# A change to a kernel

A Trainium2 kernel in raw Bass. Each change is traced through the code before it is run; then its result is given, and at the end why.

## The inputs

The reference program's inputs, by name, type and shape:

~~~text
r_dense_features: float32 [2048, 128]
ids: int32 [2048, 26]
tbl_0: float32 [12500, 128]
tbl_1: float32 [12500, 128]
tbl_2: float32 [1250, 128]
tbl_3: float32 [125000, 128]
tbl_4: float32 [1000, 128]
tbl_5: float32 [1000, 128]
tbl_6: float32 [1000, 128]
tbl_7: float32 [1250, 128]
tbl_8: float32 [1000, 128]
tbl_9: float32 [1000, 128]
tbl_10: float32 [1000, 128]
tbl_11: float32 [1000, 128]
tbl_12: float32 [1250, 128]
tbl_13: float32 [12500, 128]
tbl_14: float32 [1000, 128]
tbl_15: float32 [1250, 128]
tbl_16: float32 [1000, 128]
tbl_17: float32 [1250, 128]
tbl_18: float32 [1000, 128]
tbl_19: float32 [1000, 128]
tbl_20: float32 [12500, 128]
tbl_21: float32 [1000, 128]
tbl_22: float32 [12500, 128]
tbl_23: float32 [1250, 128]
tbl_24: float32 [12500, 128]
tbl_25: float32 [1250, 128]
W_top1: float32 [479, 512]
b_top1: float32 [512]
W_top2: float32 [512, 256]
b_top2: float32 [256]
W_top3: float32 [256, 1]
~~~

## The kernel

This version passes the check below.

~~~python
from contextlib import ExitStack
import concourse.bass as bass
from concourse import mybir
F32 = mybir.dt.float32
F32R = mybir.dt.float32r
U32 = mybir.dt.uint32
I32 = mybir.dt.int32
ACT = mybir.ActivationFunctionType
ALU = mybir.AluOpType
P = 128
NT = 26
NF = NT + 1
OH = 8
NX = NF - OH
SLOT = 32
S = P // SLOT
Q = P // S
TPP = 2
CW = TPP * P
STEPS = 8
GQ = TPP * Q // STEPS
TG = 4
NTG = -(-NX // TG)
NK = (NF - 1) // 2
WRAP = NF + NK
NOWRAP = NF - NK
KT = 3
FPK = NF // KT
KP = FPK * NK
assert OH == STEPS
SCHEDULE = []
for _k in range(STEPS):
    _tl, _at = divmod(_k, STEPS // TPP)
    SCHEDULE.append(("pick", _k))
    if _at == STEPS // TPP - 1:
        SCHEDULE += [("turn", _tl, 1), ("turn", _tl, 2)]
    SCHEDULE.append(("dots", _k))
    if _at == STEPS // TPP - 2:
        SCHEDULE += [("turn", _tl, 0)]
    if _at == STEPS // TPP - 1:
        SCHEDULE += [("turn", _tl, j) for j in range(3, NTG)]
    if _k == STEPS // 2 - 1:
        SCHEDULE.append(("mlp",))
INFLOW = [w for w in SCHEDULE if w[0] in ("pick", "turn")]
TP = len(INFLOW)
LAST_TURN = [INFLOW.index(("turn", tl, NTG - 1)) for tl in range(TPP)]
assert TP % 2 == 0
def wait_above_zero(eng, sem, count):
    if not isinstance(count, int) or count > 0:
        eng.wait_ge(sem, count)
def dlrm_tower(nc, dense, dense_cols, ids, ids_rows, gathered, picked, w1_pairs, w1_dense, b1, w2, b2, w3, z_dram,
               out):
    B, D = dense.shape
    TILES = B // P
    NP = TILES // TPP
    N1 = w1_dense.shape[1]
    N2 = w2.shape[1]
    M1 = N1 // P
    M2 = N2 // P
    MLP = M1 + M2 + 1
    V = picked[0].shape[0]
    VC = 8
    VP = V // VC
    HALF = VC // 2
    RAW = 3
    assert D == P and V == VP * VC and VP <= P and NF * NK == NF * (NF - 1) // 2
    with ExitStack() as ctx:
        def sb(name, shape, dt=F32):
            return ctx.enter_context(nc.sbuf_tensor(name, shape, dt))
        def psum(name, shape):
            return ctx.enter_context(nc.psum_tensor(name, shape, F32))
        def sem(name):
            return ctx.enter_context(nc.semaphore(name))
        ident = sb("ident", [P, P])
        idx = sb("idx", [P, TPP, NT], U32)
        x = sb("x", [P, TPP, NX, D])
        table_hl = sb("table_hl", [P, OH, VC, 2, D], F32R)
        row_id = sb("row_id", [P, VC])
        ids_b = sb("ids_b", [P, OH, CW], I32)
        onehot = sb("onehot", [P, VC, CW], F32R)
        xt = sb("xt", [P, 2, CW, SLOT])
        zs = sb("zs", [P, 2, NF, TPP, Q])
        zt = sb("zt", [P, KT + 1, CW])
        w1_sb = sb("w1_sb", [P, KT + 1, N1])
        w2_sb = sb("w2_sb", [P, M1, N2])
        w3_sb = sb("w3_sb", [P, M2])
        b1_sb = sb("b1_sb", [P, M1])
        b2_sb = sb("b2_sb", [P, M2])
        h1 = sb("h1", [P, M1, CW])
        h2 = sb("h2", [P, M2, CW])
        y_sb = sb("y_sb", [1, 2, CW])
        raw = zs[:].rearrange("p o g t q -> p (o g t q)")[0:VP, 0:RAW * VC * D].rearrange("p (r n) -> p r n", r=RAW)
        ps_t = psum("ps_t", [P, 2, TG * P])
        ps_g = psum("ps_g", [P, 2, GQ, P])
        ps_m = psum("ps_m", [P, 2, 2 * CW])
        ident_zeroed = sem("ident_zeroed")
        ident_ready = sem("ident_ready")
        pad_zeroed = sem("pad_zeroed")
        row_id_ready = sem("row_id_ready")
        raw_loaded = [sem(f"raw_loaded{i}") for i in range(RAW)]
        high_ready = sem("high_ready")
        low_ready = sem("low_ready")
        weights_loaded = sem("weights_loaded")
        ids_b_loaded = [sem(f"ids_b_loaded{i}") for i in range(2)]
        idx_loaded = [sem(f"idx_loaded{i}") for i in range(TPP)]
        dense_loaded = [sem(f"dense_loaded{i}") for i in range(TPP)]
        x_loaded = [sem(f"x_loaded{i}") for i in range(TPP)]
        onehot_made = sem("onehot_made")
        onehot_used = sem("onehot_used")
        tp_ready = sem("tp_ready")
        tp_moved = sem("tp_moved")
        dots_ready = sem("dots_ready")
        dots_moved = sem("dots_moved")
        z_stored = sem("z_stored")
        zt_loaded = sem("zt_loaded")
        mlp_ready = sem("mlp_ready")
        mlp_moved = sem("mlp_moved")
        y_stored = sem("y_stored")
        y_free = sem("y_free")
        Z_DMAS = 3 * S
        GATHERS = NX - 1
        block = ctx.enter_context(nc.Block())
        @block.sync
        def _(sp):
            def turn_pairs(u):
                src = zs[:, bass.ds(u % 2, 1)].rearrange("p o g t q -> p (o g) (t q)")
                for s in range(S):
                    at = SLOT * s
                    dst = z_dram[0:NF * WRAP, s].rearrange("(f g) q -> f g q", f=NF)
                    sp.dma_start(dst[0:NOWRAP, 1:NF], src[at:at + NOWRAP, 1:NF]).then_inc(z_stored, 16)
                    sp.dma_start(dst[NOWRAP:NF, NOWRAP + 1:NF], src[at + NOWRAP:at + NF, NOWRAP + 1:NF])\
                        .then_inc(z_stored, 16)
                    sp.dma_start(dst[NOWRAP:NF, NF:WRAP], src[at + NOWRAP:at + NF, 0:NK]).then_inc(z_stored, 16)
            def load_pairs(u):
                for k in range(KT):
                    row = FPK * k * (WRAP + 1) + 1
                    rows = z_dram[row:row + FPK * (WRAP + 1)].rearrange("(f g) s q -> f g (s q)", f=FPK)
                    sp.dma_start(zt[0:KP, k, :], rows[:, 0:NK]).then_inc(zt_loaded, 16)
                sp.dma_start(zt[:, KT, :], dense_cols[bass.ds(u, 1)].rearrange("o d n -> (o d) n"))\
                    .then_inc(zt_loaded, 16)
            def store_y(u):
                sp.wait_ge(mlp_moved, (u + 1) * MLP)
                sp.nop(nofuse=True)
                sp.dma_start(out[bass.ds(u * CW, CW)].rearrange("(o b) -> o b", o=1),
                             y_sb[:, bass.ds(u % 2, 1)].rearrange("p o n -> p (o n)")).then_inc(y_stored, 16)
                sp.wait_ge(y_stored, (u + 1) * 16)
                sp.nop(nofuse=True)
                sp.sem_inc(y_free, 1)
            def pair(u, first=False):
                sp.wait_ge(dots_moved, (u + 1) * STEPS)
                sp.nop(nofuse=True)
                turn_pairs(u)
                sp.wait_ge(z_stored, (u + 1) * (16 * Z_DMAS))
                sp.nop(nofuse=True)
                if not first:
                    sp.wait_ge(mlp_moved, (u - 1) * MLP + M1)
                    sp.nop(nofuse=True)
                load_pairs(u)
                sp.wait_ge(zt_loaded, (u + 1) * (16 * (KT + 1)))
                sp.nop(nofuse=True)
                if not first:
                    store_y(u - 1)
            sp.sem_inc(y_free, 2)
            for k in range(OH):
                if k >= RAW:
                    sp.wait_ge(low_ready, k - RAW + 1)
                sp.dma_start(raw[:, k % RAW], picked[k].rearrange("(p c) d -> p (c d)", c=VC))\
                    .then_inc(raw_loaded[k % RAW], 16)
            sp.dma_start(w1_sb[0:KP, 0:KT], w1_pairs.rearrange("(k p) n -> p k n", k=KT)).then_inc(weights_loaded, 16)
            sp.dma_start(w1_sb[:, KT], w1_dense).then_inc(weights_loaded, 16)
            sp.dma_start(w2_sb[:], w2.rearrange("(k p) n -> p k n", p=P)).then_inc(weights_loaded, 16)
            with nc.allow_non_contiguous_dma(reason="a few hundred words, once"):
                sp.dma_start(w3_sb[:], w3.rearrange("(k p) o -> p (k o)", p=P)).then_inc(weights_loaded, 16)
                sp.dma_start(b1_sb[:], b1.rearrange("(k p) -> p k", p=P)).then_inc(weights_loaded, 16)
                sp.dma_start(b2_sb[:], b2.rearrange("(k p) -> p k", p=P)).then_inc(weights_loaded, 16)
            pair(0, first=True)
            with sp.Fori(1, NP) as u:
                pair(u)
            store_y(NP - 1)
        @block.gpsimd
        def _(pool):
            def gather(tl):
                for f in range(GATHERS):
                    pool.indirect_dma_start(
                        x[:, tl, 1 + f, :], None, gathered[f][1],
                        bass.IndirectOffsetOnAxis(ap=idx[:, tl, gathered[f][0]:gathered[f][0] + 1], axis=0))\
                        .then_inc(x_loaded[tl], 16)
            nc.gpsimd.iota(row_id[:], pattern=[[1, VC]], base=0, channel_multiplier=VC,
                           allow_small_or_imprecise_dtypes=True).then_inc(row_id_ready, 1)
            nc.gpsimd.memset(ident[:], 0.0).then_inc(ident_zeroed, 1)
            nc.gpsimd.memset(xt[:, :, :, NF:SLOT], 0.0).then_inc(pad_zeroed, 1)
            pool.wait_ge(ident_zeroed, 1)
            nc.gpsimd.affine_select(out=ident[:], in_=ident[:], compare_op=ALU.not_equal, fill=1.0, base=0,
                                    pattern=[[-1, P]], channel_multiplier=1).then_inc(ident_ready, 1)
            for tl in range(TPP):
                pool.wait_ge(idx_loaded[tl], 16)
                gather(tl)
            with pool.Fori(1, NP) as u:
                for tl in range(TPP):
                    pool.wait_ge(idx_loaded[tl], (u + 1) * 16)
                    pool.nop(nofuse=True)
                    pool.wait_ge(tp_ready, (u - 1) * TP + (LAST_TURN[tl] + 1))
                    pool.nop(nofuse=True)
                    gather(tl)
        @block.tensor
        def _(pe):
            def pick(v, k, at):
                wait_above_zero(pe, tp_moved, v * TP + (at - 1))
                if isinstance(v, int) and v == 0:
                    pe.wait_ge(low_ready, k + 1)
                for c in range(VC):
                    if c % HALF == 0:
                        pe.wait_ge(onehot_made, v * (2 * OH) + (2 * k + c // HALF + 1))
                    for part in (1, 0):
                        mm = nc.tensor.matmul(ps_t[:, at % 2, 0:CW], table_hl[0:VP, k, c, part, :], onehot[0:VP, c, :],
                                              start=(c == 0 and part == 1), stop=(c == VC - 1 and part == 0))
                    if c == HALF - 1:
                        mm.then_inc(onehot_used, 1)
                mm.then_inc(tp_ready, 1)
            def turn(v, tl, j, at):
                if j == 0:
                    pe.wait_ge(dense_loaded[tl], (v + 1) * 16)
                    pe.wait_ge(x_loaded[tl], (v + 1) * (16 * GATHERS))
                wait_above_zero(pe, tp_moved, v * TP + (at - 1))
                fs = range(TG * j, min(TG * (j + 1), NX))
                for f in fs:
                    mm = nc.tensor.transpose(ps_t[:, at % 2, (f - fs[0]) * P:(f - fs[0] + 1) * P], x[:, tl, f, :],
                                             ident[:])
                mm.then_inc(tp_ready, 1)
            def dots(u, k, parity):
                if k == 0:
                    pe.wait_ge(tp_moved, (u + 1) * TP)
                wait_above_zero(pe, dots_moved, u * STEPS + (k - 1))
                for q in range(GQ):
                    a = (k * GQ + q) * S
                    mm = nc.tensor.matmul(ps_g[:, k % 2, q, 0:S * NF].rearrange("p (s f) -> p s f", s=S),
                                          xt[:, parity, a:a + S, :].rearrange("p s f -> p (s f)"),
                                          xt[:, parity, a:a + S, 0:NF], start=True, stop=True)
                mm.then_inc(dots_ready, 1)
            def mlp(u):
                pe.wait_ge(zt_loaded, (u + 1) * (16 * (KT + 1)))
                for m in range(M1):
                    wait_above_zero(pe, mlp_moved, u * MLP + max(m - 1, 0))
                    for k in range(KT + 1):
                        n = KP if k < KT else D
                        mm = nc.tensor.matmul(ps_m[:, m % 2, 0:CW], w1_sb[0:n, k, m * P:(m + 1) * P], zt[0:n, k, :],
                                              start=(k == 0), stop=(k == KT))
                    mm.then_inc(mlp_ready, 1)
                pe.wait_ge(mlp_moved, u * MLP + M1)
                for m in range(M2):
                    for k in range(M1):
                        mm = nc.tensor.matmul(ps_m[:, m % 2, 0:CW], w2_sb[:, k, m * P:(m + 1) * P], h1[:, k, :],
                                              start=(k == 0), stop=(k == M1 - 1))
                    mm.then_inc(mlp_ready, 1)
                pe.wait_ge(mlp_moved, u * MLP + (M1 + M2))
                for k in range(M2):
                    mm = nc.tensor.matmul(ps_m[0:1, 0, 0:CW], w3_sb[:, k:k + 1], h2[:, k, :],
                                          start=(k == 0), stop=(k == M2 - 1))
                mm.then_inc(mlp_ready, 1)
            def pair(u, parity, inflow=True, products=True, perceptron=True):
                at = 0
                for work in SCHEDULE:
                    if work[0] == "pick" and inflow:
                        pick(u + 1, work[1], at)
                        at += 1
                    elif work[0] == "turn" and inflow:
                        turn(u + 1, work[1], work[2], at)
                        at += 1
                    elif work[0] == "dots" and products:
                        dots(u, work[1], parity)
                    elif work[0] == "mlp" and perceptron:
                        mlp(u - 1)
            pe.wait_ge(ident_ready, 1)
            pe.wait_ge(pad_zeroed, 1)
            pair(-1, 1, products=False, perceptron=False)
            pe.wait_ge(weights_loaded, 16 * 6)
            pair(0, 0, perceptron=False)
            pair(1, 1)
            with pe.Fori(1, NP // 2 - 1) as i:
                pair(2 * i, 0)
                pair(2 * i + 1, 1)
            pair(NP - 2, 0)
            pair(NP - 1, 1, inflow=False, perceptron=False)
            mlp(NP - 2)
            mlp(NP - 1)
        @block.scalar
        def _(act):
            def load_tile(v, tl):
                t = v * TPP + tl
                act.dma_start(idx[:, tl, :],
                              ids.bitcast(U32).rearrange("(p t) f -> p t f", p=P)[:, bass.ds(t, 1)]
                              .rearrange("p o f -> p (o f)")).then_inc(idx_loaded[tl], 16)
                act.dma_start(x[:, tl, 0, :],
                              dense.rearrange("(p t) d -> p t d", p=P)[:, bass.ds(t, 1)]
                              .rearrange("p o d -> p (o d)")).then_inc(dense_loaded[tl], 16)
            def load_ids_b(v, h):
                ks = slice(h * OH // 2, (h + 1) * OH // 2)
                act.dma_start(ids_b[:, ks, :].rearrange("p k n -> p (k n)"),
                              ids_rows[bass.ds(v, 1), ks].rearrange("o k n -> o (k n)")
                              .to_broadcast([P, OH // 2 * CW])).then_inc(ids_b_loaded[h], 16)
            def move_features(v, work, at, parity, more):
                act.wait_ge(tp_ready, v * TP + (at + 1))
                if work[0] == "pick":
                    nc.scalar.copy(xt[:, parity, :, NX + work[1]], ps_t[:, at % 2, 0:CW]).then_inc(tp_moved, 1)
                    return
                tl, j = work[1:]
                n = min(TG, NX - TG * j)
                nc.scalar.copy(xt[:, parity, tl * P:(tl + 1) * P, TG * j:TG * j + n],
                               ps_t[:, at % 2, 0:n * P].rearrange("p (f b) -> p b f", f=n)).then_inc(tp_moved, 1)
                if j == NTG - 1 and more:
                    load_tile(v + 1, tl)
            def move_mlp(u, u_parity):
                for m in range(M1):
                    act.wait_ge(mlp_ready, u * MLP + (m + 1))
                    nc.scalar.activation(h1[:, m, :], ps_m[:, m % 2, 0:CW], ACT.Relu,
                                         bias=b1_sb[:, m:m + 1]).then_inc(mlp_moved, 1)
                for m in range(M2):
                    act.wait_ge(mlp_ready, u * MLP + (M1 + m + 1))
                    nc.scalar.activation(h2[:, m, :], ps_m[:, m % 2, 0:CW], ACT.Relu,
                                         bias=b2_sb[:, m:m + 1]).then_inc(mlp_moved, 1)
                act.wait_ge(mlp_ready, (u + 1) * MLP)
                act.wait_ge(y_free, u + 1)
                nc.scalar.copy(y_sb[:, u_parity, :], ps_m[0:1, 0, 0:CW]).then_inc(mlp_moved, 1)
            def pair(u, parity, perceptron=True, more=True):
                at = 0
                for work in SCHEDULE:
                    if work[0] in ("pick", "turn"):
                        if at == 0 and not (isinstance(u, int) and u < 1):
                            act.wait_ge(dots_moved, u * STEPS)
                        move_features(u + 1, work, at, parity, more)
                        at += 1
                    elif work[0] == "mlp" and perceptron:
                        move_mlp(u - 1, parity)
                    if work in (("pick", OH // 2 - 1), ("pick", OH - 1)) and more:
                        load_ids_b(u + 2, work[1] // (OH // 2))
            for tl in range(TPP):
                load_tile(0, tl)
            for h in range(2):
                load_ids_b(0, h)
            for k in range(OH):
                act.wait_ge(raw_loaded[k % RAW], 16 * (k // RAW + 1))
                nc.scalar.copy(table_hl[0:VP, k, :, 0, :], raw[:, k % RAW].rearrange("p (c d) -> p c d", c=VC))\
                    .then_inc(high_ready, 1)
            pair(-1, 0, perceptron=False)
            act.wait_ge(weights_loaded, 16 * 6)
            pair(0, 1, perceptron=False)
            pair(1, 0)
            with act.Fori(1, NP // 2 - 1) as i:
                pair(2 * i, 1)
                pair(2 * i + 1, 0)
            pair(NP - 2, 1, more=False)
            move_mlp(NP - 2, 0)
            move_mlp(NP - 1, 1)
        @block.vector
        def _(dve):
            def make_onehot(v, k):
                for c in range(VC):
                    if c == 0:
                        wait_above_zero(dve, onehot_used, v * OH + k)
                    elif c == HALF:
                        last_pick = INFLOW.index(("pick", (k - 1) % OH)) + 1
                        wait_above_zero(dve, tp_ready, v * TP + (last_pick if k > 0 else last_pick - TP))
                    last = nc.vector.tensor_scalar(onehot[0:VP, c, :], ids_b[0:VP, k, :],
                                                   row_id[0:VP, c:c + 1], None, ALU.is_equal)
                    if c % HALF == HALF - 1:
                        last.then_inc(onehot_made, 1)
            def move_dots(u, k, parity):
                dve.wait_ge(dots_ready, u * STEPS + (k + 1))
                if k == 0:
                    wait_above_zero(dve, z_stored, (u - 1) * (16 * Z_DMAS))
                tl, g = divmod(k, STEPS // TPP)
                for s in range(S):
                    rows = slice(SLOT * s, SLOT * s + NF)
                    last = nc.vector.tensor_copy(zs[rows, parity, :, tl, g * GQ:(g + 1) * GQ],
                                                 ps_g[rows, k % 2, :, s * NF:(s + 1) * NF]
                                                 .rearrange("p q g -> p g q"))
                last.then_inc(dots_moved, 1)
            def pair(u, parity, inflow=True, products=True):
                for k in range(STEPS + 1):
                    if k % (OH // 2) == 0 and k < STEPS and inflow:
                        dve.wait_ge(ids_b_loaded[k // (OH // 2)], (u + 2) * 16)
                    if k < STEPS and inflow:
                        make_onehot(u + 1, k)
                    if k >= 1 and products:
                        move_dots(u, k - 1, parity)
            dve.wait_ge(row_id_ready, 1)
            for k in range(OH):
                dve.wait_ge(high_ready, k + 1)
                nc.vector.tensor_tensor(out=table_hl[0:VP, k, :, 1, :],
                                        in0=raw[:, k % RAW].rearrange("p (c d) -> p c d", c=VC),
                                        in1=table_hl[0:VP, k, :, 0, :].bitcast(F32),
                                        op=ALU.subtract).then_inc(low_ready, 1)
            dve.wait_ge(low_ready, OH)
            pair(-1, 1, products=False)
            pair(0, 0)
            pair(1, 1)
            with dve.Fori(1, NP // 2 - 1) as i:
                pair(2 * i, 0)
                pair(2 * i + 1, 1)
            pair(NP - 2, 0)
            pair(NP - 1, 1, inflow=False)
def kernel(**inputs):
    import numpy as _np
    import concourse.bacc as _bacc
    from concourse import mybir as _mybir
    from concourse.bass_utils import run_bass_kernel_spmd as _run
    nc = _bacc.Bacc("TRN2", target_bir_lowering=False, num_devices=1)
    ids = _np.asarray(inputs["ids"])
    dense = _np.asarray(inputs["r_dense_features"])
    w1 = _np.asarray(inputs["W_top1"])
    B = ids.shape[0]
    tiles = B // P
    pairs = tiles // TPP
    rows = [inputs[f"tbl_{f}"].shape[0] for f in range(NT)]
    smallest = [f for f in range(NT) if rows[f] == min(rows)]
    picked = smallest[-OH:]
    gathered = [f for f in range(NT) if f not in picked]
    feature = [0] + [1 + t for t in gathered + picked]
    row = {}
    for i in range(NF):
        for j in range(i + 1, NF):
            row[i, j] = row[j, i] = len(row) // 2
    order = _np.array([row[feature[f], feature[(f + k) % NF]] for f in range(NF) for k in range(1, NK + 1)])
    given = {f"tbl_{f}": _np.asarray(inputs[f"tbl_{f}"]) for f in range(NT)}
    given.update({name: _np.asarray(inputs[name]) for name in ["b_top1", "W_top2", "b_top2", "W_top3"]})
    given["dense"] = dense
    given["ids"] = ids
    given["w1_pairs"] = w1[order]
    given["w1_dense"] = w1[len(row) // 2:]
    given["dense_cols"] = dense.reshape(Q, S, pairs, TPP, -1).transpose(2, 4, 1, 3, 0).reshape(pairs, -1, CW)
    given["ids_rows"] = ids[:, picked].reshape(P, pairs, TPP, OH).transpose(1, 3, 2, 0).reshape(pairs, OH, CW)
    arrays, a = {}, {}
    for name, value in given.items():
        value = _np.ascontiguousarray(value)
        arrays[f"in_{name}"] = value
        a[name] = nc.dram_tensor(f"in_{name}", value.shape, _mybir.dt.from_np(value.dtype), kind="ExternalInput").ap()
    z = nc.dram_tensor("z_scratch", (NF * (WRAP + 1) + 1, S, TPP * Q), _mybir.dt.float32, kind="Internal").ap()
    out = nc.dram_tensor("out_y", (B,), _mybir.dt.float32, kind="ExternalOutput").ap()
    dlrm_tower(nc, a["dense"], a["dense_cols"], a["ids"], a["ids_rows"], [(t, a[f"tbl_{t}"]) for t in gathered],
               [a[f"tbl_{t}"] for t in picked], a["w1_pairs"], a["w1_dense"], a["b_top1"], a["W_top2"],
               a["b_top2"], a["W_top3"], z, out)
    r = _run(nc, [arrays], core_ids=[0])
    y = r.results[0]["out_y"].reshape(pairs, S, TPP, Q)
    return _np.ascontiguousarray(y.transpose(3, 1, 0, 2)).reshape(B, 1)
~~~

## The check

Each version is built for the chip and then run in the instruction-level simulator with its race detector on. The run must end, and the outputs must be finite and agree with the reference within bounds. A version can fail by a data race, a semaphore race, a deadlock, NaN or inf, wrong values, a read of memory that it has not written, or a refusal by the build. The simulator fills memory that was never written with NaN and refuses most reads of bytes that still belong to an earlier tile.

## Change 1, to the kernel above

~~~diff
--- before.py
+++ after.py
@@ -14,6 +14,7 @@
 NX = NF - OH
 SLOT = 32
 S = P // SLOT
+SROWS = P - SLOT + NF
 Q = P // S
 TPP = 2
 CW = TPP * P
@@ -40,7 +41,11 @@
     if _at == STEPS // TPP - 1:
         SCHEDULE += [("turn", _tl, j) for j in range(3, NTG)]
     if _k == STEPS // 2 - 1:
-        SCHEDULE.append(("mlp",))
+        SCHEDULE.append(("mlp1",))
+    if _k == STEPS // 2:
+        SCHEDULE.append(("mlp2",))
+    if _k == STEPS // 2 + 1:
+        SCHEDULE.append(("mlp3",))
 INFLOW = [w for w in SCHEDULE if w[0] in ("pick", "turn")]
 TP = len(INFLOW)
 LAST_TURN = [INFLOW.index(("turn", tl, NTG - 1)) for tl in range(TPP)]
@@ -62,7 +67,6 @@
     VC = 8
     VP = V // VC
     HALF = VC // 2
-    RAW = 3
     assert D == P and V == VP * VC and VP <= P and NF * NK == NF * (NF - 1) // 2
     with ExitStack() as ctx:
         def sb(name, shape, dt=F32):
@@ -89,7 +93,7 @@
         h1 = sb("h1", [P, M1, CW])
         h2 = sb("h2", [P, M2, CW])
         y_sb = sb("y_sb", [1, 2, CW])
-        raw = zs[:].rearrange("p o g t q -> p (o g t q)")[0:VP, 0:RAW * VC * D].rearrange("p (r n) -> p r n", r=RAW)
+        raw = xt[0:VP, 1].rearrange("p b f -> p (b f)")[:, 0:OH * VC * D].rearrange("p (k n) -> p k n", k=OH)
         ps_t = psum("ps_t", [P, 2, TG * P])
         ps_g = psum("ps_g", [P, 2, GQ, P])
         ps_m = psum("ps_m", [P, 2, 2 * CW])
@@ -97,7 +101,7 @@
         ident_ready = sem("ident_ready")
         pad_zeroed = sem("pad_zeroed")
         row_id_ready = sem("row_id_ready")
-        raw_loaded = [sem(f"raw_loaded{i}") for i in range(RAW)]
+        raw_loaded = [sem(f"raw_loaded{i}") for i in range(OH)]
         high_ready = sem("high_ready")
         low_ready = sem("low_ready")
         weights_loaded = sem("weights_loaded")
@@ -110,7 +114,7 @@
         tp_ready = sem("tp_ready")
         tp_moved = sem("tp_moved")
         dots_ready = sem("dots_ready")
-        dots_moved = sem("dots_moved")
+        dots_moved = [sem(f"dots_moved{i}") for i in range(2)]
         z_stored = sem("z_stored")
         zt_loaded = sem("zt_loaded")
         mlp_ready = sem("mlp_ready")
@@ -147,8 +151,9 @@
                 sp.nop(nofuse=True)
                 sp.sem_inc(y_free, 1)
             def pair(u, first=False):
-                sp.wait_ge(dots_moved, (u + 1) * STEPS)
-                sp.nop(nofuse=True)
+                for moved in dots_moved:
+                    sp.wait_ge(moved, (u + 1) * STEPS)
+                    sp.nop(nofuse=True)
                 turn_pairs(u)
                 sp.wait_ge(z_stored, (u + 1) * (16 * Z_DMAS))
                 sp.nop(nofuse=True)
@@ -162,10 +167,7 @@
                     store_y(u - 1)
             sp.sem_inc(y_free, 2)
             for k in range(OH):
-                if k >= RAW:
-                    sp.wait_ge(low_ready, k - RAW + 1)
-                sp.dma_start(raw[:, k % RAW], picked[k].rearrange("(p c) d -> p (c d)", c=VC))\
-                    .then_inc(raw_loaded[k % RAW], 16)
+                sp.dma_start(raw[:, k], picked[k].rearrange("(p c) d -> p (c d)", c=VC)).then_inc(raw_loaded[k], 16)
             sp.dma_start(w1_sb[0:KP, 0:KT], w1_pairs.rearrange("(k p) n -> p k n", k=KT)).then_inc(weights_loaded, 16)
             sp.dma_start(w1_sb[:, KT], w1_dense).then_inc(weights_loaded, 16)
             sp.dma_start(w2_sb[:], w2.rearrange("(k p) n -> p k n", p=P)).then_inc(weights_loaded, 16)
@@ -188,7 +190,7 @@
             nc.gpsimd.iota(row_id[:], pattern=[[1, VC]], base=0, channel_multiplier=VC,
                            allow_small_or_imprecise_dtypes=True).then_inc(row_id_ready, 1)
             nc.gpsimd.memset(ident[:], 0.0).then_inc(ident_zeroed, 1)
-            nc.gpsimd.memset(xt[:, :, :, NF:SLOT], 0.0).then_inc(pad_zeroed, 1)
+            nc.gpsimd.memset(xt[:, 0, :, NF:SLOT], 0.0).then_inc(pad_zeroed, 1)
             pool.wait_ge(ident_zeroed, 1)
             nc.gpsimd.affine_select(out=ident[:], in_=ident[:], compare_op=ALU.not_equal, fill=1.0, base=0,
                                     pattern=[[-1, P]], channel_multiplier=1).then_inc(ident_ready, 1)
@@ -230,14 +232,15 @@
             def dots(u, k, parity):
                 if k == 0:
                     pe.wait_ge(tp_moved, (u + 1) * TP)
-                wait_above_zero(pe, dots_moved, u * STEPS + (k - 1))
+                for moved in dots_moved:
+                    wait_above_zero(pe, moved, u * STEPS + (k - 1))
                 for q in range(GQ):
                     a = (k * GQ + q) * S
-                    mm = nc.tensor.matmul(ps_g[:, k % 2, q, 0:S * NF].rearrange("p (s f) -> p s f", s=S),
-                                          xt[:, parity, a:a + S, :].rearrange("p s f -> p (s f)"),
+                    mm = nc.tensor.matmul(ps_g[0:SROWS, k % 2, q, 0:S * NF].rearrange("p (s f) -> p s f", s=S),
+                                          xt[:, parity, a:a + S, :].rearrange("p s f -> p (s f)")[:, 0:SROWS],
                                           xt[:, parity, a:a + S, 0:NF], start=True, stop=True)
                 mm.then_inc(dots_ready, 1)
-            def mlp(u):
+            def mlp1(u):
                 pe.wait_ge(zt_loaded, (u + 1) * (16 * (KT + 1)))
                 for m in range(M1):
                     wait_above_zero(pe, mlp_moved, u * MLP + max(m - 1, 0))
@@ -246,12 +249,14 @@
                         mm = nc.tensor.matmul(ps_m[:, m % 2, 0:CW], w1_sb[0:n, k, m * P:(m + 1) * P], zt[0:n, k, :],
                                               start=(k == 0), stop=(k == KT))
                     mm.then_inc(mlp_ready, 1)
+            def mlp2(u):
                 pe.wait_ge(mlp_moved, u * MLP + M1)
                 for m in range(M2):
                     for k in range(M1):
                         mm = nc.tensor.matmul(ps_m[:, m % 2, 0:CW], w2_sb[:, k, m * P:(m + 1) * P], h1[:, k, :],
                                               start=(k == 0), stop=(k == M1 - 1))
                     mm.then_inc(mlp_ready, 1)
+            def mlp3(u):
                 pe.wait_ge(mlp_moved, u * MLP + (M1 + M2))
                 for k in range(M2):
                     mm = nc.tensor.matmul(ps_m[0:1, 0, 0:CW], w3_sb[:, k:k + 1], h2[:, k, :],
@@ -268,11 +273,12 @@
                         at += 1
                     elif work[0] == "dots" and products:
                         dots(u, work[1], parity)
-                    elif work[0] == "mlp" and perceptron:
-                        mlp(u - 1)
+                    elif work[0] in mlp and perceptron:
+                        mlp[work[0]](u - 1)
+            mlp = {"mlp1": mlp1, "mlp2": mlp2, "mlp3": mlp3}
             pe.wait_ge(ident_ready, 1)
-            pe.wait_ge(pad_zeroed, 1)
             pair(-1, 1, products=False, perceptron=False)
+            pe.wait_ge(pad_zeroed, 2)
             pe.wait_ge(weights_loaded, 16 * 6)
             pair(0, 0, perceptron=False)
             pair(1, 1)
@@ -281,8 +287,10 @@
                 pair(2 * i + 1, 1)
             pair(NP - 2, 0)
             pair(NP - 1, 1, inflow=False, perceptron=False)
-            mlp(NP - 2)
-            mlp(NP - 1)
+            for u in (NP - 2, NP - 1):
+                mlp1(u)
+                mlp2(u)
+                mlp3(u)
         @block.scalar
         def _(act):
             def load_tile(v, tl):
@@ -309,51 +317,76 @@
                                ps_t[:, at % 2, 0:n * P].rearrange("p (f b) -> p b f", f=n)).then_inc(tp_moved, 1)
                 if j == NTG - 1 and more:
                     load_tile(v + 1, tl)
-            def move_mlp(u, u_parity):
+            def move_dots(u, k, parity):
+                act.wait_ge(dots_ready, u * STEPS + (k + 1))
+                if k == 0:
+                    wait_above_zero(act, z_stored, (u - 1) * (16 * Z_DMAS))
+                tl, g = divmod(k, STEPS // TPP)
+                for s in range(S // 2, S):
+                    rows = slice(SLOT * s, SLOT * s + NF)
+                    last = nc.scalar.copy(zs[rows, parity, :, tl, g * GQ:(g + 1) * GQ],
+                                          ps_g[rows, k % 2, :, s * NF:(s + 1) * NF].rearrange("p q g -> p g q"))
+                last.then_inc(dots_moved[1], 1)
+            def move_mlp1(u):
                 for m in range(M1):
                     act.wait_ge(mlp_ready, u * MLP + (m + 1))
                     nc.scalar.activation(h1[:, m, :], ps_m[:, m % 2, 0:CW], ACT.Relu,
                                          bias=b1_sb[:, m:m + 1]).then_inc(mlp_moved, 1)
+            def move_mlp2(u):
                 for m in range(M2):
                     act.wait_ge(mlp_ready, u * MLP + (M1 + m + 1))
                     nc.scalar.activation(h2[:, m, :], ps_m[:, m % 2, 0:CW], ACT.Relu,
                                          bias=b2_sb[:, m:m + 1]).then_inc(mlp_moved, 1)
+            def move_mlp3(u, parity):
                 act.wait_ge(mlp_ready, (u + 1) * MLP)
                 act.wait_ge(y_free, u + 1)
-                nc.scalar.copy(y_sb[:, u_parity, :], ps_m[0:1, 0, 0:CW]).then_inc(mlp_moved, 1)
-            def pair(u, parity, perceptron=True, more=True):
+                nc.scalar.copy(y_sb[:, parity, :], ps_m[0:1, 0, 0:CW]).then_inc(mlp_moved, 1)
+            def pair(u, parity, inflow=True, products=True, perceptron=True, more=True):
                 at = 0
                 for work in SCHEDULE:
-                    if work[0] in ("pick", "turn"):
+                    if work[0] in ("pick", "turn") and inflow:
                         if at == 0 and not (isinstance(u, int) and u < 1):
-                            act.wait_ge(dots_moved, u * STEPS)
-                        move_features(u + 1, work, at, parity, more)
+                            for moved in dots_moved:
+                                act.wait_ge(moved, u * STEPS)
+                        move_features(u + 1, work, at, 1 - parity, more)
                         at += 1
-                    elif work[0] == "mlp" and perceptron:
-                        move_mlp(u - 1, parity)
-                    if work in (("pick", OH // 2 - 1), ("pick", OH - 1)) and more:
-                        load_ids_b(u + 2, work[1] // (OH // 2))
+                        if work in (("pick", OH // 2 - 1), ("pick", OH - 1)) and more:
+                            load_ids_b(u + 2, work[1] // (OH // 2))
+                    elif work[0] == "dots" and products:
+                        move_dots(u, work[1], parity)
+                    elif work[0] == "mlp1" and perceptron:
+                        move_mlp1(u - 1)
+                    elif work[0] == "mlp2" and perceptron:
+                        move_mlp2(u - 1)
+                    elif work[0] == "mlp3" and perceptron:
+                        move_mlp3(u - 1, 1 - parity)
             for tl in range(TPP):
                 load_tile(0, tl)
             for h in range(2):
                 load_ids_b(0, h)
             for k in range(OH):
-                act.wait_ge(raw_loaded[k % RAW], 16 * (k // RAW + 1))
-                nc.scalar.copy(table_hl[0:VP, k, :, 0, :], raw[:, k % RAW].rearrange("p (c d) -> p c d", c=VC))\
+                act.wait_ge(raw_loaded[k], 16)
+                nc.scalar.copy(table_hl[0:VP, k, :, 0, :], raw[:, k].rearrange("p (c d) -> p c d", c=VC))\
                     .then_inc(high_ready, 1)
-            pair(-1, 0, perceptron=False)
+            pair(-1, 1, products=False, perceptron=False)
             act.wait_ge(weights_loaded, 16 * 6)
-            pair(0, 1, perceptron=False)
-            pair(1, 0)
+            act.wait_ge(low_ready, OH)
+            pair(0, 0, perceptron=False)
+            pair(1, 1)
             with act.Fori(1, NP // 2 - 1) as i:
-                pair(2 * i, 1)
-                pair(2 * i + 1, 0)
-            pair(NP - 2, 1, more=False)
-            move_mlp(NP - 2, 0)
-            move_mlp(NP - 1, 1)
+                pair(2 * i, 0)
+                pair(2 * i + 1, 1)
+            pair(NP - 2, 0, more=False)
+            pair(NP - 1, 1, inflow=False, perceptron=False)
+            for u, parity in ((NP - 2, 0), (NP - 1, 1)):
+                move_mlp1(u)
+                move_mlp2(u)
+                move_mlp3(u, parity)
         @block.vector
         def _(dve):
             def make_onehot(v, k):
+                if k % (OH // 2) == 0:
+                    dve.wait_ge(ids_b_loaded[k // (OH // 2)], (v + 1) * 16)
                 for c in range(VC):
                     if c == 0:
                         wait_above_zero(dve, onehot_used, v * OH + k)
@@ -369,36 +402,38 @@
                 if k == 0:
                     wait_above_zero(dve, z_stored, (u - 1) * (16 * Z_DMAS))
                 tl, g = divmod(k, STEPS // TPP)
-                for s in range(S):
+                for s in range(S // 2):
                     rows = slice(SLOT * s, SLOT * s + NF)
                     last = nc.vector.tensor_copy(zs[rows, parity, :, tl, g * GQ:(g + 1) * GQ],
                                                  ps_g[rows, k % 2, :, s * NF:(s + 1) * NF]
                                                  .rearrange("p q g -> p g q"))
-                last.then_inc(dots_moved, 1)
-            def pair(u, parity, inflow=True, products=True):
-                for k in range(STEPS + 1):
-                    if k % (OH // 2) == 0 and k < STEPS and inflow:
-                        dve.wait_ge(ids_b_loaded[k // (OH // 2)], (u + 2) * 16)
-                    if k < STEPS and inflow:
-                        make_onehot(u + 1, k)
-                    if k >= 1 and products:
-                        move_dots(u, k - 1, parity)
+                last.then_inc(dots_moved[0], 1)
+            def split(k):
+                dve.wait_ge(high_ready, k + 1)
+                nc.vector.tensor_tensor(out=table_hl[0:VP, k, :, 1, :],
+                                        in0=raw[:, k].rearrange("p (c d) -> p c d", c=VC),
+                                        in1=table_hl[0:VP, k, :, 0, :].bitcast(F32),
+                                        op=ALU.subtract).then_inc(low_ready, 1)
+            def pair(u, parity, inflow=True, more=True):
+                for k in range(STEPS):
+                    ahead, kk = divmod(k + 1, OH)
+                    if more if ahead else inflow:
+                        make_onehot(u + 1 + ahead, kk)
+                    move_dots(u, k, parity)
             dve.wait_ge(row_id_ready, 1)
             for k in range(OH):
-                dve.wait_ge(high_ready, k + 1)
-                nc.vector.tensor_tensor(out=table_hl[0:VP, k, :, 1, :],
-                                        in0=raw[:, k % RAW].rearrange("p (c d) -> p c d", c=VC),
-                                        in1=table_hl[0:VP, k, :, 0, :].bitcast(F32),
-                                        op=ALU.subtract).then_inc(low_ready, 1)
+                split(k)
+                make_onehot(0, k)
             dve.wait_ge(low_ready, OH)
-            pair(-1, 1, products=False)
+            nc.vector.memset(xt[:, 1, :, NF:SLOT], 0.0).then_inc(pad_zeroed, 1)
+            make_onehot(1, 0)
             pair(0, 0)
             pair(1, 1)
             with dve.Fori(1, NP // 2 - 1) as i:
                 pair(2 * i, 0)
                 pair(2 * i + 1, 1)
-            pair(NP - 2, 0)
-            pair(NP - 1, 1, inflow=False)
+            pair(NP - 2, 0, more=False)
+            pair(NP - 1, 1, inflow=False, more=False)
 def kernel(**inputs):
     import numpy as _np
     import concourse.bacc as _bacc
~~~

### Trace

1. Hunks in order.
- `SROWS = P - SLOT + NF` = 128-32+27 = 123.
- SCHEDULE: `mlp` becomes `mlp1`, `mlp2`, `mlp3` at k = 3, 4, 5.
- `RAW` goes; `raw` moves from `zs` to `xt[0:VP, 1]`, 8 slots; `raw_loaded` becomes 8 semaphores.
- `dots_moved` becomes two semaphores; SP, PE and ACT wait on both.
- SP raw loads lose the `low_ready` wait.
- Pool memset covers only `xt[:, 0]` pads; DVE memsets the `xt[:, 1]` pads; `pad_zeroed` wait is 2 and later.
- `dots` writes `ps_g[0:SROWS]`.
- PE and ACT perceptron functions are split; ACT gains `move_dots` for s = 2, 3; ACT parity now means the dots parity.
- DVE: `move_dots` for s = 0, 1; `split` interleaved with `make_onehot(0, k)`; one-hots run one step ahead.

2. Schedule by hand: p0 d0 p1 d1 p2 d2 t00 p3 t01 t02 d3 t03 t04 mlp1 p4 d4 mlp2 p5 d5 mlp3 p6 d6 t10 p7 t11 t12 d7 t13 t14. INFLOW has 8+10 = 18 items, unchanged, so `TP % 2 == 0` and `LAST_TURN` hold.

3. `raw` size: one partition of `xt[:, 1]` holds 256*32 = 8192 words; OH*VC*D = 8*8*128 = 8192. It fits exactly. No SBUF buffer grows.

4. Does anything touch `xt[:, 1]` while raw lives there? Pool now writes `xt[:, 0, :, NF:SLOT]` only. ACT in `pair(-1, 1)` passes `1 - parity` = 0, so it fills `xt[:, 0]`. Its first write to `xt[:, 1]` is in `pair(0, 0)`, after `act.wait_ge(low_ready, OH)`. Low counts 8 only after all eight subtracts, each of which waited `high_ready`, which waited `raw_loaded[k]`. The DVE memset follows `dve.wait_ge(low_ready, OH)`. The loads, both readers and the overwriters are thus chained by completion semaphores. The removed SP wait protected slot reuse, and no slot is reused.

5. Pads: dots(0) reads `xt[:, 0]` pads from Pool, dots(1) reads `xt[:, 1]` pads from DVE. `pe.wait_ge(pad_zeroed, 2)` stands before `pair(0, 0)`. Two engines increment that semaphore, so could the wait be met by differing increments? The total is exactly 2 and no wait at 1 remains, hence both are always needed. PE's `pair(-1)` has products off and reads no pad. The memset bytes 27..31 are disjoint from ACT's feature bytes 0..26.

6. `dots` with 123 stationary columns: the pads used are those of slots 0 to 2; slot 3 ends at 96+27 = 123. Readers take rows 0-26, 32-58, 64-90, 96-122, so every row read is written. Output and stationary counts agree.

7. ACT and DVE now both read `ps_g`, possibly the same bank in the same cycle. DVE takes partitions 0-58, quadrants 0 and 1; ACT takes 64-122, quadrants 2 and 3. The Trainium skill's PSUM page says that two engines on one bank collide per 32-partition quadrant, and that different quadrants ran clean. PE reuses a `k % 2` half (4 KiB, two banks) only after both semaphores reach u*8+(k-1), that is, after step k-2 is moved by both engines. For u=0, k=2 this is 1; for u=1, k=0 it is 7. Correct.

8. Operand legality of the new ACT copy: fp32 PSUM to fp32 SBUF, start partitions 64 and 96, shapes [27, 27, 8] on both sides. ScalarE may read PSUM, and the skill's advanced page allows one instruction to read several banks. Only the s=3 copy increments; the PSUM page calls the ScalarE queue strict FIFO, so s=2 precedes it, just as DVE's earlier copies precede its last one.

9. `zs` reuse: both movers at k=0 wait `z_stored` >= (u-1)*192. At u=2 that is 192, turn_pairs(0) finished. SP waits both `dots_moved` at (u+1)*8 before turning. The two engines write disjoint partitions.

10. `xt` reuse: ACT in pair(u) overwrites the buffer of dots(u-1) after both semaphores are at least u*8. For u=0 no wait is needed, since parity 1 has no earlier dots. Those counts imply that PE finished the reads.

11. DVE startup: does `make_onehot(0, k)` wedge? k=1 waits `onehot_used` 1, from pick(0,0), which needs `low_ready` 1 and `onehot_made` 1; split(0) and make_onehot(0,0) already ran. Pick needs `tp_moved` from ACT, which first does eight high copies depending only on loads. Turns need gathers, which need idx loads issued at ACT's start. After make_onehot(0,7), the memset, then make_onehot(1,0): it waits `ids_b_loaded[0]` >= 32, issued by ACT in pair(-1) after moving pick 3, and `onehot_used` 8. Both arrive.

12. Steady DVE: pair(u), k=0 makes onehot(u+1,1), then moves dots 0. PE in the meantime does p0, d0, p1, d1 with p1 satisfied; p2 needs onehot 2, made after move 0, which needs d0 and, as in step 9, `z_stored` >= (u-1)*192. At k=7, `divmod(8, 8)` gives ahead 1, kk 0: onehot(u+2,0) needs pick(u+1,7), which PE issues before d7, and ids loaded after pick 3. PE's p7 needs onehot(u+1,7), made at k=6 before move 6. No cycle.

13. One-hot overwrite: c=0 waits `onehot_used` v*8+k, the previous pick's first half; c=4 waits `tp_ready` at the previous pick. For v=1,k=0 that is last_pick, pick 7 of pair -1. `ids_b` half h is reloaded after `tp_ready` for pick 3 or 7, so its readers are done.

14. Tail: DVE pair(NP-2, more=False) makes onehot(NP-1, 1..7); (NP-1, 0) came from pair(NP-3). The last pair makes none. ACT's last loads are those of NP-1, in pair(NP-3). Counts match.

15. Perceptron: PE and ACT share one order. ACT finishes move_mlp1 before moving p4; PE issues all of mlp1 before p4. PE's mlp2 waits u*MLP+M1, all incremented by then. mlp3 on ACT waits `y_free` u+1, starting from 2; store_y(u-2) finishes in SP pair(u-1), before its next turn_pairs and load_pairs(u), which mlp1(u) already waited for. `1 - parity` is the parity of u-1, matching SP's `u % 2`. Does SP cycle with ACT through `z_stored`? turn_pairs(u-2) follows store_y(u-4), finished by mlp3(u-4) in pair(u-3). It closes.

16. Weighing: no fault found. The riskiest new access is ACT and DVE reading one `ps_g` bank together, closed by `range(S // 2, S)` against `range(S // 2)`, which gives separate quadrants; next is raw under `xt[:, 1]`, closed by `act.wait_ge(low_ready, OH)`. The remaining doubt is whether the detector judges banks more coarsely. The forecast is a pass.

Verdict before the run: it passes the check (chance of passing: 84 in 100).

### Result

The version passed the check.

## Why change 1 passed

A near version deadlocked:

~~~text
DeadlockException: Deadlock detected!
simulate(): machine quiescent with 22 timeline(s) still parked — deadlock:
  core 0 I-2657: parked on SemWait { wait: SyncWait { sync_type: semaphore, id: 125, ant_name: Some("tp_ready"), wait_mode: sem_ge_imm, wait_value: Some(1), wait_reg: None }, receive_overhead_ns: 8 }
  core 0 I-3386: parked on SemWait { wait: SyncWait { sync_type: semaphore, id: 124, ant_name: Some("onehot_used"), wait_mode: sem_ge_imm, wait_value: Some(1), wait_reg: None }, receive_overhead_ns: 7 }
[cut]
~~~

From that version to this one:

~~~diff
--- before.py
+++ after.py
@@ -278,6 +278,6 @@
             mlp = {"mlp1": mlp1, "mlp2": mlp2, "mlp3": mlp3}
             pe.wait_ge(ident_ready, 1)
+            pair(-1, 1, products=False, perceptron=False)
             pe.wait_ge(pad_zeroed, 2)
-            pair(-1, 1, products=False, perceptron=False)
             pe.wait_ge(weights_loaded, 16 * 6)
             pair(0, 0, perceptron=False)
~~~

The easiest place to break is startup, because the change puts the second `pad_zeroed` increment behind work that needs PE. DVE issues `nc.vector.memset(xt[:, 1, :, NF:SLOT], 0.0).then_inc(pad_zeroed, 1)` only after the loop of `split(k)` and `make_onehot(0, k)`. In that loop `make_onehot(0, 1)` waits for `onehot_used` 1, and only PE's `pick(0, 0)` gives it.

The order that holds is `pair(-1, 1, products=False, perceptron=False)` first, then `pe.wait_ge(pad_zeroed, 2)`. The first call has its products off and reads no pad, so the wait need only precede `pair(0, 0, perceptron=False)`.

The near version swaps these two lines. PE then waits for 2 while only Pool's increment can come, so no pick runs. DVE cannot pass `onehot_used` 1, and its memset is never reached. The message agrees: I-3386 is parked on `onehot_used` at 1, likely DVE in `make_onehot(0, 1)`. I-2657 is parked on `tp_ready` at 1, likely ACT's first `move_features`. PE's own parked wait is not among the printed lines.

The rule comes from the code: the engine that feeds a chain must not, before it has fed it, wait on an increment placed after that chain. The other new risk, ACT and DVE in one PSUM bank, is kept to separate quadrants by `range(S // 2)` and `range(S // 2, S)`. The simulator's pass says nothing about the chip.

The trace in hindsight. No conclusion is found false, but two statements are. Step 5 calls 27..31 and 0..26 bytes; they are fp32 columns of a slot, and they are disjoint all the same. Step 15 says of PE's `mlp2` wait that the counts are "all incremented by then"; p4 and d4 do not wait for ACT's `move_mlp1`, so PE may reach that wait first, and it is the wait on `mlp_moved` that keeps the order. Step 5 placed `pad_zeroed` before `pair(0, 0)` and noted that `pair(-1)` reads no pad; step 11 ran DVE's startup and found that `onehot_used` 1 comes from `pick(0,0)`. Together they decide the case, but neither says that an earlier pad wait would close a cycle, and step 16 named other accesses as the riskiest.

The result settles step 16's doubt about "whether the detector judges banks more coarsely" for this check only: the split by quadrants was accepted. Recounted: 8192 words of `raw`, 18 inflow items, 123 rows and 192 for `z_stored` all agree with the code. No step rested on a left-out line.

To carry over. When an initialisation moves to another engine behind work that waits on a consumer, list what that engine needs before its increment, and check that the consumer's wait for it stands after the work that supplies those needs and before the first read.
